# A change to a kernel

A Trainium2 kernel in raw Bass. Each change is traced through the code before it is run; then its result is given, and at the end why.

## The inputs

From the reference program:

~~~python
kernel_name = 'mk_cond_resid_d2_seqx_r8_15dd5c'
~~~

The reference program's inputs, by name, type and shape:

~~~text
x: float32 [128, 32, 512]
itok_B_0_2: int32 [128]
itok_B_78_3631: int32 [128]
L0_cond_W: float32 [512, 512]
L0_cond_lora_A: float32 [5, 512, 32]
L0_cond_lora_B_w: float32 [512, 32]
L1_cond_log_dt: float32 [32]
L1_cond_C: float32 [32, 64, 2]
L1_cond_log_A_real: float32 [32, 64]
L1_cond_A_imag: float32 [32, 64]
L1_cond_D: float32 [32]
~~~

## The kernel

This version passes the check below. Parts that the changes do not touch are left out, as marked.

~~~python
from contextlib import ExitStack
import math
import concourse.bass as bass
from concourse import mybir
F32 = mybir.dt.float32
F32R = mybir.dt.float32r
BF16 = mybir.dt.bfloat16
I32 = mybir.dt.int32
ALU = mybir.AluOpType
ACT = mybir.ActivationFunctionType
P = 128
H = 32
L = 512
CH = L // P
NLAB = 5
RANK = 32
LOW = (NLAB - 1) * RANK
LORA_SCALING = 0.5
NST = 64
LB = 32
LA = L // LB
HG = P // LA
NG = H // HG
PADK = P + L
GH = 4
GROUPS = H // GH
HALF = L // 2
# ... lines 28 to 35 stand in the diff
def conditioned_residual(nc, xt, idx, wt, a_lab, ab, log_dt, ssm, d_skip, out):
    ctx = ExitStack()
    with ctx:
        def sb(name, shape, dt=F32):
            return ctx.enter_context(nc.sbuf_tensor(name, shape, dt))
        def ps(name, shape):
            return ctx.enter_context(nc.psum_tensor(name, shape, F32))
        def sem(name):
            return ctx.enter_context(nc.semaphore(name))
        x_all = sb("x_all", [P, H, L])
        x_hi = sb("x_hi", [P, 2 * GH, L], F32R)
        x_lo = sb("x_lo", [P, 2 * GH, L], F32R)
        xs_hi = sb("xs_hi", [P, XR, L], F32R)
        xs_lo = sb("xs_lo", [P, XR, L], F32R)
# ... lines 50 to 64 stand in the diff
        idx_f = sb("idx_f", [P, 2, P])
        lab_neg = sb("lab_neg", [P, P])
# ... lines 67 to 73 stand in the diff
        d_at = sb("d_at", [P, H])
        ex = sb("ex", [P, 2, H])
        e_k = sb("e_k", [P, 2, H])
        e_r = sb("e_r", [P, 2, H])
        e_p = sb("e_p", [P, 2, H])
        e_i = sb("e_i", [P, 2, H], I32)
        half_a = sb("half_a", [P, H])
# ... lines 81 to 83 left out
        recip = sb("recip", [P, H])
        ramp_b = sb("ramp_b", [P, LB])
        ramp_a = sb("ramp_a", [P, LA])
        shift = sb("shift", [P, 2])
# ... lines 88 to 106 stand in the diff
        k_pst = ps("k_ps", [P, 2, L])
        k_ps = k_pst[:].rearrange("p b (g n) -> p (b g) n", n=HG * LB)
        y2_ps = [k_pst[:, 0, :], k_pst[:, 1, :]]
        fold_ps = [k_pst[:, 0, :], k_pst[:, 1, :], low_ps[:, 0, :], low_ps[:, 1, :]]
        x0_load = [sem(f"x0_load{c}") for c in range(CH)]
        x_load = [sem(f"x_load{g}") for g in range(1, GROUPS)]
# ... lines 113 to 125 left out
        b_lo_done = sem("b_lo_done")
        a_diffed = sem("a_diffed")
        a_hi_done = sem("a_hi_done")
        a_lo_done = sem("a_lo_done")
        folded = sem("folded")
        w_sum = sem("w_sum")
        w_hi_done = sem("w_hi_done")
        w_lo_done = sem("w_lo_done")
# ... lines 134 to 137 left out
        x_used = sem("x_used")
        low_done = sem("low_done")
        low_read = sem("low_read")
        lowst_hi = sem("lowst_hi")
        lowst_hi2 = sem("lowst_hi2")
        lowst_lo = sem("lowst_lo")
        y_done = sem("y_done")
        y_read = sem("y_read")
        pool_own = sem("pool_own")
        k_base = sem("k_base")
        k_args = sem("k_args")
        k_gains = sem("k_gains")
        k_funcs = sem("k_funcs")
        k_den = sem("k_den")
        k_recip = sem("k_recip")
        k_factors = sem("k_factors")
        k_fac_hi = sem("k_fac_hi")
        k_fac_lo = sem("k_fac_lo")
# ... lines 156 to 161 stand in the diff
        t_lo_done = sem("t_lo_done")
        y2_done = sem("y2_done")
        o_done = sem("o_done")
        block = ctx.enter_context(nc.Block())
        def f32(ap):
            return ap.bitcast(F32)
# ... lines 168 to 171 left out
        def cols(c):
            return slice(c * P, (c + 1) * P)
        def heads_of(g):
            return slice(GH * g, GH * g + GH)
        def buf_of(g):
            return slice(GH * (g % 2), GH * (g % 2) + GH)
        def split_count(g):
# ... lines 179 to 190 stand in the diff
                sp.dma_start(x_all[:, heads_of(g), :], xt[:, heads_of(g), :]).then_inc(x_load[g - 1], 16)
            sp.dma_start(ab_raw[:], ab).then_inc(ab_load, 16)
            for c in range(CH):
                sp.dma_start(x_all[:, 0:GH, cols(c)], xt[:, 0:GH, cols(c)]).then_inc(x0_load[c], 16)
            for half in range(2):
                rows = slice(NST * half, NST * half + NST)
                sp.dma_start(logs[rows, 1, :], ssm[:, 0, :]).then_inc(prm_load, 16)
                sp.dma_start(prm[rows, :, :], ssm[:, 1:4, :]).then_inc(prm_load, 16)
            sp.dma_start(logs[:, 0, :], log_dt.rearrange("(o h) -> o h", o=1).broadcast_to([P, H]))\
                .then_inc(prm_load, 16)
            sp.dma_start(d_all[:], d_skip.rearrange("(o h) -> o h", o=1).broadcast_to([P, H])).then_inc(prm_load, 16)
            load_x(1)
            sp.dma_start(idx_i[:], idx.rearrange("(o t) b -> o t b", o=1).broadcast_to([P, 2, P])).then_inc(idx_load, 16)
            for g in range(2, GROUPS):
                load_x(g)
            sp.wait_ge(consts, 3)
            sp.dma_start(k_pad[:, L:PADK], zeros[:]).then_inc(zeros_stored, 16)
            sp.wait_ge(k_out, 1)
            for j in range(HG):
                rows = k_pad[j:H:HG, 0:L].rearrange("g (a b) -> a g b", b=LB)
                sp.dma_start(rows, k_sb[LA * j:LA * j + LA, :, LB * j:LB * j + LB]).then_inc(k_stored, 16)
            sp.wait_ge(k_stored, 16 * HG)
            sp.wait_ge(zeros_stored, 16)
            def load_t(k):
                if k >= RAW:
# ... lines 216 to 221 stand in the diff
            for h in range(LAST):
                if AHEAD + h < H:
                    load_t(AHEAD + h)
                sp.wait_ge(o_done, h + 1)
                sp.dma_start(out[:, h, :], x_all[:, h, :]).then_inc(out_stored, 16)
            sp.wait_ge(o_done, H)
            sp.dma_start(out[:, LAST, HALF:L], x_all[:, LAST, HALF:L]).then_inc(out_stored, 16)
            sp.wait_ge(o_done, H + 1)
            sp.dma_start(out[:, LAST, 0:HALF], x_all[:, LAST, 0:HALF]).then_inc(out_stored, 16)
            sp.wait_ge(out_stored, 16 * (H + 1))
        @block.gpsimd
        def _(pool):
            own = [0]
            def step(ins):
                own[0] += 1
                ins.then_inc(pool_own, 1)
                pool.wait_ge(pool_own, own[0])
# ... lines 239 to 279 left out
            ts(e_i[:], e_k[:], 127.0, float(2 ** 23), ALU.add, ALU.mult)
# ... lines 281 to 283 left out
            tt(re_dta[:], dt, neg_re, ALU.mult)
            ts(re_dta[:], re_dta[:], -1.0, 0.0, ALU.mult, ALU.add)
            ts(half_a[:], re_dta[:], 0.5, 0.0, ALU.mult, ALU.add)
# ... lines 287 to 292 stand in the diff
            tt(T[0], neg_re, neg_re, ALU.mult)
            tt(T[1], a_im, a_im, ALU.mult)
            tt(T[0], T[0], T[1], ALU.add)
            ts(T[1], tanh, -1.0, 1.0, ALU.mult, ALU.add)
# ... lines 297 to 314 left out
            tt(T[9], T[8], T[9], ALU.add)
            tt(T[8], c_re, T[7], ALU.mult)
            tt(T[10], c_im, T[6], ALU.mult)
            tt(T[10], T[8], T[10], ALU.subtract)
            pool.wait_ge(k_recip, 1)
            ts(recip[:], recip[:], 2.0, 0.0, ALU.mult, ALU.add)
            tt(T[9], T[9], recip[:], ALU.mult)
# ... lines 322 to 327 stand in the diff
            for k in range(H):
                pool.wait_ge(t_hi_done, k + 1)
                if k >= TR:
                    pool.wait_ge(y2_done, k - TR + 1)
                g.tensor_tensor(t_lo[:, k % TR, :], t_raw[:, k % RAW, ::-1], f32(t_hi[:, k % TR, :]),
                                ALU.subtract).then_inc(t_lo_done, 1)
        @block.scalar
        def _(act):
            s = nc.scalar
            def load_w(c):
                act.dma_start(w_raw[:, c, :], wt[cols(c), :]).then_inc(w_load[c], 16)
            def split_chunk_hi(c):
                act.wait_ge(x0_load[c], 16)
                s.copy(x_hi[:, 0:GH, cols(c)], x_all[:, 0:GH, cols(c)]).then_inc(x_hi_done, 1)
# ... lines 342 to 346 left out
            act.dma_start(a_raw[:], a_lab).then_inc(a_load, 16)
# ... lines 348 to 350 left out
            s.copy(a_hi[:], a_diff[:]).then_inc(a_hi_done, 1)
            act.wait_ge(ab_load, 16)
            s.mul(b_stack[:], ab_raw[0:3 * RANK, P:P + L], LORA_SCALING).then_inc(b_hi_done, 1)
            def split_x_hi(g, pair):
                act.wait_ge(x_load[g - 1], 16)
                if g >= 2:
                    act.wait_ge(x_used, g - 1)
                b, h = GH * (g % 2) + 2 * pair, GH * g + 2 * pair
# ... lines 359 to 365 stand in the diff
                s.copy(low_stack[2 * RANK:3 * RANK, g % 2, :], sel).then_inc(lowst_hi2, 1)
            def evict(g, i):
                act.wait_ge(y_done, CH * g + i + 1)
                d = chunk_order(g)[i]
# ... lines 370 to 377 stand in the diff
                act.wait_ge(t_load[k % RAW], 16 * (k // RAW + 1))
                if k >= TR:
                    act.wait_ge(y2_done, k - TR + 1)
                s.copy(t_hi[:, k % TR, :], t_raw[:, k % RAW, ::-1]).then_inc(t_hi_done, 1)
            def ahead(h):
# ... lines 383 to 430 stand in the diff
            mm = nc.tensor.matmul
            pe.wait_ge(warm_zero, 1)
            for _ in range(WARM):
                mm(low_ps[:, 0, :], warm[:, 0:P], warm[:], start=True, stop=True)
            pe.wait_ge(consts, 2)
            for c in range(CH):
                mm(fold_ps[c][:, cols(c)], ident[:], ident2[:], start=True, stop=False, skip_group_check=True)
            pe.wait_ge(ab_load, 16)
            for c in range(CH):
                r = slice(RANK * c, RANK * c + RANK)
                mm(fold_ps[c], ab_raw[r, 0:P], ab_raw[r, P:P + L], start=False, stop=True,
                   skip_group_check=True).then_inc(folded, 1)
            def moving(t, g, c):
                return t[:, buf_of(g), cols(c)]
            def by_head(o):
                return o.rearrange("p (h b) -> p h b", b=P)
# ... lines 447 to 456 left out
            def times_b(g, d):
                pe.wait_ge(lowst_hi2, g + 1)
                pe.wait_ge(lowst_lo, g + 1)
                mm(y_bank(g, d), b_stack[:, cols(d)], low_stack[:, g % 2, :], start=False, stop=True,
                   skip_group_check=True).then_inc(y_done, 1)
            def chunk(c):
                pe.wait_ge(x_hi_done, c + 1)
                for d in range(CH):
                    if c > 0 or d % 2 == 0:
                        pe.wait_ge(w_hi_done, c + 2 if c > 0 else d // 2 + 1)
                    mm(by_head(y_ps[:, d, :]), w_hi[:, c, cols(d)], moving(x_hi, 0, c), start=(c == 0), stop=False,
                       skip_group_check=True)
                pe.wait_ge(x_lo_done, c + 1)
                for d in range(CH):
                    mm(by_head(y_ps[:, d, :]), w_hi[:, c, cols(d)], moving(x_lo, 0, c), start=False, stop=False,
                       skip_group_check=True)
                pe.wait_ge(w_lo_done, c + 1)
                for d in range(CH):
                    last = mm(by_head(y_ps[:, d, :]), w_lo[:, c, cols(d)], moving(x_hi, 0, c), start=False, stop=False,
                              skip_group_check=True)
                return last
            def low_group(g):
# ... lines 479 to 482 left out
                for c in range(CH):
                    last = low(g, c)
                last.then_inc(low_done, 1)
            def base_of(g, d):
# ... lines 487 to 492 left out
                for c in range(CH):
                    last = base(g, d, c)
                return last
            def k_matmuls():
                pe.wait_ge(k_fac_hi, 1)
                pe.wait_ge(k_fac_lo, 1)
                pe.wait_ge(y_read, CH + 2)
                for n in range(NG):
                    o = k_ps[:, n, :]
                    rows = slice(NQ + n * HG * LA, NQ + (n + 1) * HG * LA)
                    at = slice(n * HG * LB, (n + 1) * HG * LB)
                    mm(o, fac_hi[:, rows], fac_hi[:, at], start=True, stop=False, skip_group_check=True)
                    mm(o, fac_lo[:, rows], fac_hi[:, at], start=False, stop=False, skip_group_check=True)
                    last = mm(o, fac_hi[:, rows], fac_lo[:, at], start=False, stop=True, skip_group_check=True)
                last.then_inc(k_product, 1)
            def blocks(o, h, lag, first, n, ends):
                b, u = h % XR, h % TR
                x = slice((first - lag) * P, (first - lag + n) * P)
                mm(o, t_hi[:, u, cols(lag)], xs_hi[:, b, x], start=(lag == 0), stop=False, skip_group_check=True)
                mm(o, t_lo[:, u, cols(lag)], xs_hi[:, b, x], start=False, stop=False, skip_group_check=True)
                return mm(o, t_hi[:, u, cols(lag)], xs_lo[:, b, x], start=False, stop=ends, skip_group_check=True)
            def wait_head(h):
                pe.wait_ge(xs_hi_done, h + 1)
                pe.wait_ge(xs_lo_done, h + 1)
                pe.wait_ge(t_hi_done, h + 1)
                pe.wait_ge(t_lo_done, h + 1)
                if h >= 2:
# ... lines 520 to 527 stand in the diff
            chunk(2)
            pe.wait_ge(a_hi_done, 1)
            pe.wait_ge(a_lo_done, 1)
            pe.wait_ge(x_hi_done, CH)
            pe.wait_ge(x_lo_done, CH)
            pe.wait_ge(w_sum, CH + 1)
            for c in range(CH):
                last = low(0, c)
            last.then_inc(low_done, 1)
            chunk(3).then_inc(x_used, 1)
# ... lines 538 to 541 left out
            pe.wait_ge(b_lo_done, 1)
            for d in chunk_order(0):
                times_b(0, d)
            base_of(1, 2)
# ... lines 546 to 571 stand in the diff
                first = max(2, lag)
                last = blocks(y2_ps[1][:, first * P:L], LAST, lag, first, CH - first, lag == CH - 1)
            last.then_inc(y2_done, 1)
            pe.wait_ge(o_done, LAST)
            for lag in range(2):
                last = blocks(y2_ps[0][:, lag * P:HALF], LAST, lag, lag, 2 - lag, lag == 1)
            last.then_inc(y2_done, 1)
        @block.vector
        def _(dve):
            v = nc.vector
            own = [0]
            def step(ins):
                own[0] += 1
                ins.then_inc(dve_own, 1)
                dve.wait_ge(dve_own, own[0])
            def split_chunk(c):
# ... lines 588 to 595 left out
                dve.wait_ge(w_hi_done, c + 2)
                v.tensor_tensor(w_lo[:, c, :], w_raw[:, c, :], f32(w_hi[:, c, :]), ALU.subtract)\
                    .then_inc(w_lo_done, 1)
            v.memset(warm[:], 0.0).then_inc(warm_zero, 1)
            mid, lo = slice(RANK, 2 * RANK), slice(2 * RANK, 3 * RANK)
            for c in range(CH):
                split_chunk(c)
                if c == 2:
                    dve.wait_ge(a_load, 16)
                    v.tensor_tensor(a_diff[:].rearrange("p c (n r) -> p c n r", r=RANK), a_raw[:, :, 1:NLAB, :],
                                    a_raw[:, :, 0:1, :].to_broadcast([P, CH, NLAB - 1, RANK]),
                                    ALU.subtract).then_inc(a_diffed, 1)
            dve.wait_ge(a_hi_done, 1)
            v.tensor_tensor(a_lo[:], a_diff[:], f32(a_hi[:]), ALU.subtract).then_inc(a_lo_done, 1)
# ... lines 610 to 615 stand in the diff
            step(v.tensor_copy(idx_f[:], idx_i[:]))
            step(v.tensor_scalar(lab_neg[:], lab_f, 0.0, float(NLAB), ALU.is_lt, ALU.mult))
            step(v.tensor_tensor(lab_f, lab_f, lab_neg[:], ALU.add))
            step(v.tensor_scalar(lab_f, lab_f, 0.0, float(NLAB - 1), ALU.max, ALU.min))
            step(v.tensor_scalar(lab_mask[:], lab_f, lab_of[:], None, ALU.is_equal))
            def split_x_lo(g, pair):
                dve.wait_ge(x_hi_done, split_count(g - 1) + pair + 1)
                b, h = GH * (g % 2) + 2 * pair, GH * g + 2 * pair
                v.tensor_tensor(x_lo[:, b:b + 2, :], x_all[:, h:h + 2, :], f32(x_hi[:, b:b + 2, :]),
                                ALU.subtract).then_inc(x_lo_done, 1)
            def select_low(g):
                dve.wait_ge(low_done, g + 1)
                if g > 0:
                    dve.wait_ge(lowst_hi2, g)
                    dve.wait_ge(lowst_lo, g)
                for q in range(NLAB - 1):
                    rows = slice(q * RANK, (q + 1) * RANK)
                    v.copy_predicated(
                        low_sel[:], lab_mask[rows, :].unsqueeze(1).to_broadcast([RANK, GH, P]),
                        low_ps[rows, g % 2, :].rearrange("p (h b) -> p h b", b=P)).then_inc(low_read, 1)
                    dve.wait_ge(low_read, (NLAB - 1) * g + q + 1)
                if g == 1:
                    split_x_lo(2, 0)
                dve.wait_ge(lowst_hi, g + 1)
                v.tensor_tensor(low_stack[mid, g % 2, :], low_sel[:].rearrange("r h b -> r (h b)"),
                                f32(low_stack[0:RANK, g % 2, :]), ALU.subtract).then_inc(lowst_lo, 1)
            def split_xs_lo(h):
                dve.wait_ge(xs_hi_done, h + 1)
                v.tensor_tensor(xs_lo[:, h % XR, :], x_all[:, h, :], f32(xs_hi[:, h % XR, :]),
                                ALU.subtract).then_inc(xs_lo_done, 1)
# ... lines 646 to 674 left out
            def k_scale():
                dve.wait_ge(k_gains, 1)
                q, cu, cv = phase[:, Q_AT:U_AT], phase[:, U_AT:V_AT], phase[:, V_AT:S_AT]
                def by_head(o, col):
                    o = o.rearrange("p (h n) -> p h n", n=LA)
                    tt(o, o, col.unsqueeze(2).to_broadcast([P, H, LA]), ALU.mult)
                tt(q, q, mag[:, 0:NQ], ALU.mult)
                tt(cu, cu, mag[:, NQ:NQ + NP], ALU.mult)
                tt(cv, cv, mag[:, NQ:NQ + NP], ALU.mult)
                by_head(cu, tmp[:, 9, :])
                by_head(cv, tmp[:, 10, :])
                v.tensor_tensor(cu, cu, cv, ALU.add).then_inc(k_factors, 1)
            mask = len_mask[:].rearrange("p d b -> p (d b)")
            def merge(h):
                if h + LEAD < H:
# ... lines 690 to 727 stand in the diff
                v.copy_predicated(x_all[:, LAST, c], mask[:, c], y2_ps[1 - n][:, c]).then_inc(o_done, 1)
def kernel(x, itok_B_0_2, itok_B_78_3631, L0_cond_W, L0_cond_lora_A, L0_cond_lora_B_w,
           L1_cond_log_dt, L1_cond_C, L1_cond_log_A_real, L1_cond_A_imag, L1_cond_D):
# ... lines 731 to 756 left out
~~~

## The check

Each version is built for the chip and then run in the instruction-level simulator with its race detector on. The run must end, and the outputs must be finite and agree with the reference within bounds. A version can fail by a data race, a semaphore race, a deadlock, NaN or inf, wrong values, a read of memory that it has not written, or a refusal by the build. The simulator fills memory that was never written with NaN and refuses most reads of bytes that still belong to an earlier tile.

## Change 1, to the kernel above

~~~diff
--- before.py
+++ after.py
@@ -28,8 +28,8 @@
 RAW, TR, XR, LEAD = 4, 5, 4, 3
 WARM = 7
 ACT_KGEN, DVE_KGEN, PE_KGEN = 3, 3, 5
-MASK_GROUP = 5
-BETWEEN = {}
+PAIRS = (6,)
+FIRST = PAIRS[0]
 ROUND = 1.5 * 2.0 ** 23
 LN2_HI = 0.693145751953125
 LN2_LO = 1.42860682030941723e-6
@@ -50,15 +50,22 @@
         w_raw = sb("w_raw", [P, CH, L])
         w_hi = sb("w_hi", [P, CH, L], F32R)
         w_lo = sb("w_lo", [P, CH, L], F32R)
-        a_raw = sb("a_raw", [P, CH, NLAB, RANK])
-        a_diff = sb("a_diff", [P, CH, LOW])
         a_hi = sb("a_hi", [P, CH, LOW], F32R)
         a_lo = sb("a_lo", [P, CH, LOW], F32R)
-        ab_raw = sb("ab_raw", [P, P + L])
+        a_sum_hi = sb("a_sum_hi", [P, 2, LOW], F32R)
+        a_sum_lo = sb("a_sum_lo", [P, 2, LOW], F32R)
+        b_diff = sb("b_diff", [3 * RANK, HALF], F32R)
         b_stack = sb("b_stack", [3 * RANK, L], F32R)
         low_sel = sb("low_sel", [RANK, GH, P])
         low_stack = sb("low_stack", [3 * RANK, 2, L], F32R)
-        warm = sb("warm", [P, L], BF16)
+        with ExitStack() as starting:
+            a_raw = starting.enter_context(nc.sbuf_tensor("a_raw", [P, CH, NLAB, RANK], F32))
+            a_diff = starting.enter_context(nc.sbuf_tensor("a_diff", [P, CH, LOW], F32))
+            ab_raw = starting.enter_context(nc.sbuf_tensor("ab_raw", [P, P + L], F32))
+            warm = starting.enter_context(nc.sbuf_tensor("warm", [P, L], BF16))
+        xe_hi = sb("xe_hi", [P, GH, HALF], F32R)
+        xe_lo = sb("xe_lo", [P, GH, HALF], F32R)
+        a_sum = a_raw[:].rearrange("p c n r -> p (c n r)")[:, 0:2 * LOW].rearrange("p (c m) -> p c m", m=LOW)
         ident = sb("ident", [P, P], BF16)
         ident2 = sb("ident2", [P, P], BF16)
         idx_i = sb("idx_i", [P, 2, P], I32)
@@ -67,7 +74,6 @@
         lab_of = sb("lab_of", [P, 1])
         lab_mask = sb("lab_mask", [P, P], I32)
         l_iota = sb("l_iota", [P, CH])
-        len_mask = sb("len_mask", [P, CH, P], I32)
         logs = sb("logs", [P, 2, H])
         prm = sb("prm", [P, 3, H])
         d_all = sb("d_all", [P, H])
@@ -88,19 +94,21 @@
         sign = sb("sign", [P, 1])
         NQ, NP = H * LB, H * LA
         Q_AT, U_AT, V_AT, S_AT = 0, NQ, NQ + NP, NQ + 2 * NP
-        fac_hi = sb("fac_hi", [P, NQ + NP], F32R)
-        fac_lo = sb("fac_lo", [P, NQ + NP], F32R)
-        k_sb = sb("k_sb", [P, NG, HG * LB])
         zeros = sb("zeros", [H, P])
+        s_hi = sb("s_hi", [P, 3, 2, HALF], F32R)
         with ExitStack() as early:
-            def sb_early(name, shape):
-                return early.enter_context(nc.sbuf_tensor(name, shape, F32))
-            phase = sb_early("phase", [P, NQ + 2 * NP + 2 * H])
-            whole = sb_early("whole", [P, NQ + 2 * NP + 2 * H])
-            mag = sb_early("mag", [P, NQ + NP])
+            phase = early.enter_context(nc.sbuf_tensor("phase", [P, NQ + 2 * NP + 2 * H], F32))
+            fac_hi = early.enter_context(nc.sbuf_tensor("fac_hi", [P, NQ + NP], F32R))
+            fac_lo = early.enter_context(nc.sbuf_tensor("fac_lo", [P, NQ + NP], F32R))
         t_hi = sb("t_hi", [P, TR, L], F32R)
         t_lo = sb("t_lo", [P, TR, L], F32R)
         t_raw = w_raw
+        with ExitStack() as early:
+            whole = early.enter_context(nc.sbuf_tensor("whole", [P, NQ + 2 * NP + 2 * H], F32))
+            mag = early.enter_context(nc.sbuf_tensor("mag", [P, NQ + NP], F32))
+        s_lo = sb("s_lo", [P, 3, 2, HALF], F32R)
+        k_sb = sb("k_sb", [P, NG, HG * LB])
+        len_mask = sb("len_mask", [P, CH, P], I32)
         k_pad = nc.dram_tensor("k_pad", (H, PADK), F32).ap()
         y_ps = ps("y_ps", [P, CH, L])
         low_ps = ps("low_ps", [P, 2, L])
@@ -156,6 +164,22 @@
         k_product = sem("k_product")
         k_copied = sem("k_copied")
         k_out = sem("k_out")
+        a_summed = sem("a_summed")
+        a_sum_hi_done = sem("a_sum_hi_done")
+        a_sum_lo_done = sem("a_sum_lo_done")
+        b_diffed = sem("b_diffed")
+        b_diff_hi_done = sem("b_diff_hi_done")
+        b_diff_lo_done = sem("b_diff_lo_done")
+        s_sum = sem("s_sum")
+        s_hi_done = sem("s_hi_done")
+        s_lo_done = sem("s_lo_done")
+        x_sum = sem("x_sum")
+        op_hi_done = sem("op_hi_done")
+        op_lo_done = sem("op_lo_done")
+        x11_lo_done = sem("x11_lo_done")
+        m_done = sem("m_done")
+        alpha_read = sem("alpha_read")
+        mixed = sem("mixed")
         xs_hi_done = sem("xs_hi_done")
         xs_lo_done = sem("xs_lo_done")
         t_hi_done = sem("t_hi_done")
@@ -179,12 +203,52 @@
             return CH + 2 * g
         def w_parts(c):
             return ((1, slice(0, HALF)), (2, slice(HALF, L))) if c == 0 else ((c + 2, slice(0, L)),)
-        def heads_between(g):
-            at = sum(sum(BETWEEN[i]) for i in BETWEEN if i < g)
-            a, b, c = BETWEEN.get(g, (0, 0, 0))
-            return range(at, at + a), range(at + a, at + a + b), range(at + a + b, at + a + b + c)
-        TAIL = sum(sum(n) for n in BETWEEN.values())
         LAST = H - 1
+        fst, snd = slice(0, HALF), slice(HALF, L)
+        w11, w12 = w_raw[:, 0:2, fst], w_raw[:, 2:4, fst]
+        w21, w22 = w_raw[:, 0:2, snd], w_raw[:, 2:4, snd]
+        s_raw = [w22, w11, w21, w12]
+        s_high = [s_hi[:, 0, :, :], s_hi[:, 1, :, :], s_hi[:, 2, :, :], w_hi[:, 0:2, snd]]
+        s_low = [s_lo[:, 0, :, :], s_lo[:, 1, :, :], s_lo[:, 2, :, :], w_lo[:, 0:2, snd]]
+        def raw_of(i, name):
+            heads = heads_of(PAIRS[i] + (name in ("T3", "X12", "X22", "T2")))
+            return x_all[:, heads, fst if name in ("X11", "T1", "X12", "T3") else snd]
+        def in_ring(t, at):
+            return t[:, at:at + 2, :].rearrange("p s (h c) -> p (s h) c", c=HALF)
+        buf_a, buf_b = buf_of(0), buf_of(1)
+        place = {"R0": (in_ring(xs_hi, 0), in_ring(xs_lo, 0)), "R1": (in_ring(xs_hi, 2), in_ring(xs_lo, 2)),
+                 "E": (xe_hi[:], xe_lo[:]),
+                 "A0": (x_hi[:, buf_a, fst], x_lo[:, buf_a, fst]), "A1": (x_hi[:, buf_a, snd], x_lo[:, buf_a, snd]),
+                 "B0": (x_hi[:, buf_b, fst], x_lo[:, buf_b, fst]), "B1": (x_hi[:, buf_b, snd], x_lo[:, buf_b, snd])}
+        follows = {"X11": "X11", "X22": "T2", "X21": "T1", "T3": "T3", "T2": "X21", "T4": "X22", "T1": "T4"}
+        places = [{"X11": "R0", "X21": "R1", "X22": "E", "T3": "A0", "T2": "A1", "T4": "B0", "T1": "B1"}]
+        for _ in PAIRS[1:]:
+            places.append({name: places[-1][follows[name]] for name in follows})
+        def hi_of(i, name):
+            return place[places[i][name]][0]
+        def lo_of(i, name):
+            return place[places[i][name]][1]
+        op_order = ("X11", "X21", "X22", "T3", "T2", "T4", "T1")
+        sum_order = ("T1", "T3", "T2", "T4")
+        m_order = ("M1", "M6", "M5", "M7", "M2", "M3", "M4")
+        mix_order = ("U2", "U3", "C22", "C12", "C21")
+        used_by = {"X11": "M1", "X21": "M2", "X22": "M3", "T4": "M4", "T1": "M5", "T2": "M6", "T3": "M7"}
+        def hi_at(i, name):
+            return 7 * i + op_order.index(name) + 1
+        def lo_at(i, name):
+            return 6 * i + op_order.index(name)
+        def sum_at(i, name):
+            return 4 * i + sum_order.index(name) + 1
+        def m_at(i, name, banks=2):
+            return 14 * i + 2 * m_order.index(name) + banks
+        def mix_at(i, name, banks=2):
+            return 10 * i + 2 * mix_order.index(name) + banks
+        def ring_user(at):
+            i = len(PAIRS) - 1
+            return m_at(i, next(used_by[name] for name in used_by if places[i][name] == at))
+        alpha = [k_pst[:, 0, :], k_pst[:, 1, :]]
+        beta = [y_ps[:, 0, :], y_ps[:, 1, :]]
+        gamma = [y_ps[:, 2, :], y_ps[:, 3, :]]
         @block.sync
         def _(sp):
             def load_x(g):
@@ -216,6 +280,7 @@
                     sp.wait_ge(t_lo_done, k - RAW + 1)
                 window = bass.AP(k_pad.tensor, k * PADK, [[1, P], [1, L]])
                 sp.dma_start(t_raw[:, k % RAW, :], window).then_inc(t_load[k % RAW], 16)
+            sp.wait_ge(s_lo_done, 4)
             AHEAD = RAW + TR - 2
             for k in range(AHEAD):
                 load_t(k)
@@ -287,6 +352,36 @@
             tt(turns[:], a_im, dt, ALU.mult)
             ts(turns[:], turns[:], 1.0 / (2.0 * math.pi), 0.0, ALU.mult, ALU.add)
             g.nop().then_inc(k_base, 1)
+            pool.wait_ge(w_hi_done, CH + 1)
+            pool.wait_ge(w_lo_done, CH)
+            g.tensor_tensor(w22, w21, w22, ALU.add).then_inc(s_sum, 1)
+            pool.wait_ge(s_sum, 1)
+            g.tensor_tensor(w21, w21, w11, ALU.subtract).then_inc(s_sum, 1)
+            pool.wait_ge(s_sum, 2)
+            g.tensor_tensor(w11, w22, w11, ALU.subtract).then_inc(s_sum, 1)
+            pool.wait_ge(s_sum, 3)
+            g.tensor_tensor(w12, w12, w11, ALU.subtract).then_inc(s_sum, 1)
+            def split_s_lo(n):
+                pool.wait_ge(s_hi_done, n + 1)
+                g.tensor_tensor(s_low[n], s_raw[n], f32(s_high[n]), ALU.subtract).then_inc(s_lo_done, 1)
+            def sums(i):
+                x11, x12, x21, x22 = [raw_of(i, name) for name in ("X11", "X12", "X21", "X22")]
+                pool.wait_ge(op_hi_done, hi_at(i, "X11"))
+                g.tensor_tensor(lo_of(i, "X11"), x11, f32(hi_of(i, "X11")), ALU.subtract).then_inc(x11_lo_done, 1)
+                pool.wait_ge(x_load[PAIRS[i]], 16)
+                pool.wait_ge(x11_lo_done, i + 1)
+                g.tensor_tensor(x11, x12, x11, ALU.subtract).then_inc(x_sum, 1)
+                pool.wait_ge(x_sum, sum_at(i, "T1"))
+                g.tensor_tensor(x12, x12, x22, ALU.subtract).then_inc(x_sum, 1)
+                pool.wait_ge(x_sum, sum_at(i, "T3"))
+                pool.wait_ge(op_lo_done, lo_at(i, "X22"))
+                g.tensor_tensor(x22, x22, x11, ALU.subtract).then_inc(x_sum, 1)
+                pool.wait_ge(x_sum, sum_at(i, "T2"))
+                g.tensor_tensor(x21, x21, x22, ALU.subtract).then_inc(x_sum, 1)
+            sums(0)
+            pool.wait_ge(k_args, 1)
+            for n in range(3):
+                split_s_lo(n)
             pool.wait_ge(k_funcs, 3)
             tanh, sin_half, sin_one = half_a[:], phase[:, S_AT:S_AT + H], phase[:, S_AT + H:]
             T = [tmp[:, i, :] for i in range(12)]
@@ -322,6 +417,9 @@
             ts(T[9], T[9], sign[:], 1.0, ALU.mult, ALU.mult)
             tt(T[10], T[10], recip[:], ALU.mult)
             g.nop().then_inc(k_gains, 1)
+            split_s_lo(3)
+            for i in range(1, len(PAIRS)):
+                sums(i)
             pool.wait_ge(k_copied, 1)
             at_zero = k_sb[:].rearrange("p n (j b) -> p n j b", b=LB)[:, :, :, LB - 1]
             g.tensor_tensor(at_zero, at_zero, d_at[:].rearrange("p (n j) -> p n j", j=HG), ALU.add).then_inc(k_out, 1)
@@ -359,7 +457,9 @@
                 s.copy(x_hi[:, b:b + 2, :], x_all[:, h:h + 2, :]).then_inc(x_hi_done, 1)
             def stack_low(g):
                 act.wait_ge(low_read, (NLAB - 1) * (g + 1))
-                if g >= 2:
+                if g - 2 >= FIRST:
+                    act.wait_ge(m_done, m_at((g - 2 - FIRST) // 2, "M4" if g in PAIRS else "M3"))
+                elif g >= 2:
                     act.wait_ge(y_done, CH * (g - 1))
                 sel = low_sel[:].rearrange("r h b -> r (h b)")
                 s.copy(low_stack[0:RANK, g % 2, :], sel).then_inc(lowst_hi, 1)
@@ -370,8 +470,15 @@
                 s.copy(x_all[:, heads_of(g), cols(d)], y_bank(g, d).rearrange("p (h b) -> p h b", b=P))\
                     .then_inc(y_read, 1)
             def split_xs_hi(h):
-                act.wait_ge(y_read, CH * (h // GH + 1))
-                if h >= XR:
+                if h < GH * FIRST:
+                    act.wait_ge(y_read, CH * (h // GH + 1))
+                else:
+                    i = (h // GH - FIRST) // 2
+                    act.wait_ge(alpha_read, 4 * i + 4)
+                    act.wait_ge(mixed, mix_at(i, "C21"))
+                if h < XR:
+                    act.wait_ge(m_done, ring_user("R0" if h < 2 else "R1"))
+                else:
                     act.wait_ge(y2_done, h - XR + 1)
                 s.copy(xs_hi[:, h % XR, :], x_all[:, h, :]).then_inc(xs_hi_done, 1)
             def split_t_hi(k):
@@ -383,48 +490,104 @@
                 if h + LEAD < H:
                     split_t_hi(h + LEAD)
                     split_xs_hi(h + LEAD)
-            first = min(BETWEEN, default=GROUPS - 1)
-            for g in range(GROUPS):
+            def split_op_hi(i, name):
+                if name in sum_order:
+                    act.wait_ge(x_sum, sum_at(i, name))
+                if i > 0:
+                    act.wait_ge(m_done, m_at(i - 1, used_by[follows[name]]))
+                elif name in sum_order:
+                    act.wait_ge(x_used, FIRST - (name in ("T3", "T2")))
+                s.copy(hi_of(i, name), raw_of(i, name)).then_inc(op_hi_done, 1)
+            def k_functions():
+                act.wait_ge(k_args, 1)
+                s.activation(half_a[:], half_a[:], ACT.Tanh).then_inc(k_funcs, 1)
+                s.activation(mag[:], mag[:], ACT.Exp).then_inc(k_funcs, 1)
+                s.activation(phase[:], phase[:], ACT.Sin, scale=2.0 * math.pi).then_inc(k_funcs, 1)
+            def k_factors_hi():
+                act.wait_ge(k_factors, 1)
+                s.copy(fac_hi[:], phase[:, 0:NQ + NP]).then_inc(k_fac_hi, 1)
+            def copy_k():
+                act.wait_ge(k_product, 1)
+                s.copy(k_sb[:], k_ps).then_inc(k_copied, 1)
+            for g in range(FIRST):
                 if g == 0:
                     split_x_hi(1, 0)
                     split_x_hi(1, 1)
-                elif 1 < g < GROUPS - 1:
+                elif 1 < g < FIRST - 1:
                     split_x_hi(g + 1, 0)
                     split_x_hi(g + 1, 1)
+                if g == 2:
+                    for n in range(3):
+                        act.wait_ge(s_sum, 4)
+                        s.copy(s_high[n], s_raw[n]).then_inc(s_hi_done, 1)
+                    act.wait_ge(x_load[FIRST - 1], 16)
+                    split_op_hi(0, "X11")
+                    split_op_hi(0, "X21")
+                    act.wait_ge(a_summed, 1)
+                    s.copy(a_sum_hi[:], a_sum).then_inc(a_sum_hi_done, 1)
+                    act.wait_ge(b_diffed, 1)
+                    s.mul(b_diff[:], ab_raw[0:3 * RANK, P:P + HALF], LORA_SCALING).then_inc(b_diff_hi_done, 1)
+                if g == FIRST - 1:
+                    split_op_hi(0, "T3")
+                    split_op_hi(0, "T2")
                 if g != 1:
                     stack_low(g)
+                if g == 2:
+                    act.wait_ge(x_load[FIRST], 16)
+                    act.wait_ge(a_sum_lo_done, 1)
+                    act.wait_ge(b_diff_lo_done, 1)
+                    split_op_hi(0, "X22")
                 if g == 0:
                     split_x_hi(2, 0)
                     split_x_hi(2, 1)
                     stack_low(1)
-                if g == ACT_KGEN:
-                    act.wait_ge(k_args, 1)
-                    s.activation(half_a[:], half_a[:], ACT.Tanh).then_inc(k_funcs, 1)
-                    s.activation(mag[:], mag[:], ACT.Exp).then_inc(k_funcs, 1)
-                after_1, after_2, after_3 = heads_between(g)
                 evict(g, 0)
                 evict(g, 1)
+                if g == ACT_KGEN:
+                    k_functions()
                 if g == PE_KGEN:
-                    act.wait_ge(k_factors, 1)
-                    s.copy(fac_hi[:], phase[:, 0:NQ + NP]).then_inc(k_fac_hi, 1)
-                if g == ACT_KGEN:
-                    s.activation(phase[:], phase[:], ACT.Sin, scale=2.0 * math.pi).then_inc(k_funcs, 1)
-                if g == first:
+                    k_factors_hi()
+                evict(g, 2)
+                if g == PE_KGEN:
+                    copy_k()
+                evict(g, 3)
+            for i, g in enumerate(PAIRS):
+                heads_a = heads_of(g)
+                split_op_hi(i, "T4")
+                split_op_hi(i, "T1")
+                if i == 0:
+                    s.copy(s_high[3], s_raw[3]).then_inc(s_hi_done, 1)
+                if g == PE_KGEN + 1 and i > 0:
+                    copy_k()
+                stack_low(g)
+                act.wait_ge(op_lo_done, lo_at(i, "T4"))
+                for d in range(2):
+                    act.wait_ge(m_done, m_at(i, "M1", d + 1))
+                    s.copy(x_all[:, heads_a, cols(2 + d)], alpha[d].rearrange("p (h b) -> p h b", b=P))\
+                        .then_inc(alpha_read, 1)
+                stack_low(g + 1)
+                if i + 1 < len(PAIRS):
+                    act.wait_ge(x_load[g + 2], 16)
+                    split_op_hi(i + 1, "X11")
+                if g == PE_KGEN - 1:
+                    k_factors_hi()
+                if i + 1 == len(PAIRS):
                     for h in range(LEAD):
                         split_t_hi(h)
-                        split_xs_hi(h)
-                for h in after_1:
-                    ahead(h)
-                evict(g, 2)
-                for h in after_2:
-                    ahead(h)
-                if g == PE_KGEN:
-                    act.wait_ge(k_product, 1)
-                    s.copy(k_sb[:], k_ps).then_inc(k_copied, 1)
-                evict(g, 3)
-                for h in after_3:
-                    ahead(h)
-            for h in range(TAIL, H):
+                        if h < 2:
+                            split_xs_hi(h)
+                act.wait_ge(op_lo_done, lo_at(i, "T1"))
+                for d in range(2):
+                    act.wait_ge(m_done, m_at(i, "M2", d + 1))
+                    s.copy(x_all[:, heads_a, cols(d)], alpha[d].rearrange("p (h b) -> p h b", b=P))\
+                        .then_inc(alpha_read, 1)
+                if i + 1 < len(PAIRS):
+                    act.wait_ge(x_load[g + 1], 16)
+                    for name in ("X21", "X22", "T3", "T2"):
+                        split_op_hi(i + 1, name)
+            for h in range(2, LEAD):
+                split_xs_hi(h)
+            for h in range(H):
                 ahead(h)
         @block.tensor
         def _(pe):
@@ -520,8 +683,13 @@
                     pe.wait_ge(o_done, h - 1)
             def pass2(h):
                 wait_head(h)
-                for lag in range(CH):
-                    last = blocks(y2_ps[h % 2][:, lag * P:L], h, lag, lag, CH - lag, lag == CH - 1)
+                o, b, u = y2_ps[h % 2], h % XR, h % TR
+                near, far = cols(0), cols(CH - 1)
+                for t, x in ((t_hi, xs_hi), (t_lo, xs_hi), (t_hi, xs_lo)):
+                    mm(o, t[:, u, near], x[:, b, :], start=(t is t_hi and x is xs_hi), stop=False, skip_group_check=True)
+                    mm(o[:, far], t[:, u, far], x[:, b, near], start=False, stop=False, skip_group_check=True)
+                for lag in (1, 2):
+                    last = blocks(o[:, lag * P:L], h, lag, lag, CH - lag, lag == 2)
                 last.then_inc(y2_done, 1)
             chunk(0)
             chunk(1)
@@ -546,26 +714,115 @@
             base_of(1, 3).then_inc(x_used, 1)
             for d in range(CH):
                 times_b(1, d)
-            for g in range(2, GROUPS):
-                after_1, after_2, after_3 = heads_between(g)
+            for g in range(2, FIRST):
                 low_group(g)
                 base_of(g, 0)
                 base_of(g, 1)
                 times_b(g, 0)
                 times_b(g, 1)
-                for h in after_1:
-                    pass2(h)
                 base_of(g, 2)
                 times_b(g, 2)
-                for h in after_2:
-                    pass2(h)
                 base_of(g, 3).then_inc(x_used, 1)
                 if g == PE_KGEN:
                     k_matmuls()
                 times_b(g, 3)
-                for h in after_3:
-                    pass2(h)
-            for h in range(TAIL, LAST):
+            def three(o, wh, wl, x, xl, start, stop):
+                mm(o, wh, x, start=start, stop=False, skip_group_check=True)
+                mm(o, wl, x, start=False, stop=False, skip_group_check=True)
+                return mm(o, wh, xl, start=False, stop=stop, skip_group_check=True)
+            def low_of(g, first, stop, wh, wl, i, name):
+                o = by_head(low_ps[:, g % 2, :])
+                for c in range(2):
+                    last = three(o, wh[:, c, :], wl[:, c, :], hi_of(i, name)[:, :, cols(c)],
+                                 lo_of(i, name)[:, :, cols(c)], first and c == 0, stop and c == 1)
+                return last
+            def product(o, d, wh, wl, i, name, start):
+                for c in range(2):
+                    last = three(by_head(o[d]), wh[:, c, cols(d)], wl[:, c, cols(d)], hi_of(i, name)[:, :, cols(c)],
+                                 lo_of(i, name)[:, :, cols(c)], start and c == 0, False)
+                return last
+            def plus_b(o, d, b, g):
+                return mm(o[d], b, low_stack[:, g % 2, :], start=False, stop=True, skip_group_check=True)
+            def wait_op(i, name):
+                pe.wait_ge(op_hi_done, hi_at(i, name))
+                if name != "X11":
+                    pe.wait_ge(op_lo_done, lo_at(i, name))
+            def wait_low(g):
+                pe.wait_ge(lowst_hi2, g + 1)
+                pe.wait_ge(lowst_lo, g + 1)
+            w11_hi, w11_lo = w_hi[:, 0:2, fst], w_lo[:, 0:2, fst]
+            w12_hi, w12_lo = w_hi[:, 2:4, fst], w_lo[:, 2:4, fst]
+            w22_hi, w22_lo = w_hi[:, 2:4, snd], w_lo[:, 2:4, snd]
+            def pair(i):
+                g = PAIRS[i]
+                pe.wait_ge(x11_lo_done, i + 1)
+                wait_op(i, "X21")
+                pe.wait_ge(low_read, (NLAB - 1) * (g - 1))
+                low_of(g, True, False, a_hi[:, 0:2, :], a_lo[:, 0:2, :], i, "X11")
+                low_of(g, False, True, a_hi[:, 2:4, :], a_lo[:, 2:4, :], i, "X21").then_inc(low_done, 1)
+                wait_op(i, "X22")
+                if i == 0:
+                    pe.wait_ge(a_sum_hi_done, 1)
+                    pe.wait_ge(a_sum_lo_done, 1)
+                pe.wait_ge(low_read, (NLAB - 1) * g)
+                low_of(g + 1, True, False, a_sum_hi[:], a_sum_lo[:], i, "X22")
+                wait_op(i, "T3")
+                low_of(g + 1, False, True, a_hi[:, 0:2, :], a_lo[:, 0:2, :], i, "T3").then_inc(low_done, 1)
+                if g == PE_KGEN + 1:
+                    pe.wait_ge(k_copied, 1)
+                elif i == 0:
+                    pe.wait_ge(y_read, CH + 2)
+                if i > 0:
+                    pe.wait_ge(alpha_read, 4 * i)
+                for d in range(2):
+                    product(alpha, d, w11_hi, w11_lo, i, "X11", True).then_inc(m_done, 1)
+                wait_op(i, "T2")
+                pe.wait_ge(s_hi_done, 3)
+                pe.wait_ge(s_lo_done, 3)
+                for d in range(2):
+                    if i > 0:
+                        pe.wait_ge(mixed, mix_at(i - 1, "C21", d + 1))
+                    else:
+                        pe.wait_ge(y_read, CH * (FIRST - 1) + d + 1)
+                    product(beta, d, s_high[1], s_low[1], i, "T2", True).then_inc(m_done, 1)
+                wait_op(i, "T1")
+                for d in range(2):
+                    if i > 0:
+                        pe.wait_ge(mixed, mix_at(i - 1, "C12", d + 1))
+                    else:
+                        pe.wait_ge(y_read, CH * (FIRST - 1) + d + 3)
+                    product(gamma, d, s_high[0], s_low[0], i, "T1", True)
+                    if d == 0:
+                        wait_low(g + 1)
+                    plus_b(gamma, d, b_stack[:, cols(2 + d)], g + 1).then_inc(m_done, 1)
+                for d in range(2):
+                    pe.wait_ge(mixed, mix_at(i, "U2", d + 1))
+                    product(beta, d, s_high[2], s_low[2], i, "T3", False).then_inc(m_done, 1)
+                for d in range(2):
+                    pe.wait_ge(alpha_read, 4 * i + d + 1)
+                    product(alpha, d, w12_hi, w12_lo, i, "X21", False)
+                    plus_b(alpha, d, b_stack[:, cols(d)], g).then_inc(m_done, 1)
+                if i == 0:
+                    pe.wait_ge(s_hi_done, 4)
+                    pe.wait_ge(s_lo_done, 4)
+                    pe.wait_ge(b_diff_hi_done, 1)
+                    pe.wait_ge(b_diff_lo_done, 1)
+                for d in range(2):
+                    pe.wait_ge(mixed, mix_at(i, "C22", d + 1))
+                    product(gamma, d, s_high[3], s_low[3], i, "X22", False)
+                    plus_b(gamma, d, b_diff[:, cols(d)], g + 1).then_inc(m_done, 1)
+                for d in range(2):
+                    pe.wait_ge(mixed, mix_at(i, "U3", d + 1))
+                    product(beta, d, w22_hi, w22_lo, i, "T4", False)
+                    plus_b(beta, d, b_stack[:, cols(2 + d)], g).then_inc(m_done, 1)
+            for i in range(len(PAIRS)):
+                pair(i)
+                if PAIRS[i] == PE_KGEN - 1:
+                    pe.wait_ge(alpha_read, 4 * i + 4)
+                    k_matmuls()
+            for h in range(LAST):
+                if h < 2:
+                    pe.wait_ge(alpha_read, 4 * len(PAIRS) - 1 + h)
                 pass2(h)
             wait_head(LAST)
             for lag in range(CH):
@@ -610,6 +867,11 @@
             dve.wait_ge(b_hi_done, 1)
             v.scalar_tensor_tensor(b_stack[lo, :], ab_raw[lo, P:P + L], LORA_SCALING, f32(b_stack[lo, :]),
                                    ALU.mult, ALU.subtract).then_inc(b_lo_done, 1)
+            dve.wait_ge(a_lo_done, 1)
+            v.tensor_tensor(a_sum, a_diff[:, 0:2, :], a_diff[:, 2:4, :], ALU.add).then_inc(a_summed, 1)
+            dve.wait_ge(b_lo_done, 1)
+            v.tensor_tensor(ab_raw[0:3 * RANK, P:P + HALF], ab_raw[0:3 * RANK, P:P + HALF],
+                            ab_raw[0:3 * RANK, P + HALF:P + L], ALU.subtract).then_inc(b_diffed, 1)
             dve.wait_ge(idx_load, 16)
             dve.wait_ge(consts, 5)
             lab_f, len_f = idx_f[:, 0, :], idx_f[:, 1, :]
@@ -690,38 +952,89 @@
                     split_xs_lo(h + LEAD)
                 dve.wait_ge(y2_done, h + 1)
                 v.copy_predicated(x_all[:, h, :], mask, y2_ps[h % 2]).then_inc(o_done, 1)
-            first = min(BETWEEN, default=GROUPS - 1)
-            for g in range(GROUPS):
+            def split_op_lo(i, name):
+                dve.wait_ge(op_hi_done, hi_at(i, name))
+                v.tensor_tensor(lo_of(i, name), raw_of(i, name), f32(hi_of(i, name)), ALU.subtract)\
+                    .then_inc(op_lo_done, 1)
+            def k_factors_lo():
+                dve.wait_ge(k_fac_hi, 1)
+                v.tensor_tensor(fac_lo[:], phase[:, 0:NQ + NP], f32(fac_hi[:]), ALU.subtract).then_inc(k_fac_lo, 1)
+            def length_mask():
+                for d in range(CH):
+                    step(v.tensor_scalar(len_mask[:, d, :], len_f, l_iota[:, d:d + 1], None, ALU.is_gt))
+            for g in range(FIRST):
                 if g == 0:
                     split_x_lo(1, 0)
                     split_x_lo(1, 1)
                 select_low(g)
                 if g == 1:
                     split_x_lo(2, 1)
-                elif 1 < g < GROUPS - 1:
+                elif 1 < g < FIRST - 1:
                     split_x_lo(g + 1, 0)
                     split_x_lo(g + 1, 1)
-                if g == MASK_GROUP:
-                    for d in range(CH):
-                        step(v.tensor_scalar(len_mask[:, d, :], len_f, l_iota[:, d:d + 1], None, ALU.is_gt))
                 if g == 1:
                     k_phases()
                 if g == 2:
+                    split_op_lo(0, "X21")
+                    dve.wait_ge(a_sum_hi_done, 1)
+                    v.tensor_tensor(a_sum_lo[:], a_sum, f32(a_sum_hi[:]), ALU.subtract).then_inc(a_sum_lo_done, 1)
+                    dve.wait_ge(b_diff_hi_done, 1)
+                    v.scalar_tensor_tensor(b_diff[lo, :], ab_raw[lo, P:P + HALF], LORA_SCALING, f32(b_diff[lo, :]),
+                                           ALU.mult, ALU.subtract).then_inc(b_diff_lo_done, 1)
                     k_wraps()
+                    split_op_lo(0, "X22")
                 if g == DVE_KGEN:
                     k_reciprocal()
                 if g == DVE_KGEN + 1:
                     k_scale()
                 if g == PE_KGEN:
-                    dve.wait_ge(k_fac_hi, 1)
-                    v.tensor_tensor(fac_lo[:], phase[:, 0:NQ + NP], f32(fac_hi[:]), ALU.subtract).then_inc(k_fac_lo, 1)
-                if g == first:
-                    for h in range(LEAD):
+                    k_factors_lo()
+                    length_mask()
+                if g == FIRST - 1:
+                    split_op_lo(0, "T3")
+                    split_op_lo(0, "T2")
+            for i, g in enumerate(PAIRS):
+                a, b = heads_of(g), heads_of(g + 1)
+                def mix(d, o, p, bank, m):
+                    dve.wait_ge(m_done, m_at(i, m, d + 1))
+                    v.tensor_tensor(o, p, bank[d].rearrange("p (h b) -> p h b", b=P), ALU.add).then_inc(mixed, 1)
+                split_op_lo(i, "T4")
+                split_op_lo(i, "T1")
+                select_low(g)
+                select_low(g + 1)
+                for d in range(2):
+                    dve.wait_ge(alpha_read, 4 * i + d + 1)
+                    mix(d, x_all[:, b, cols(d)], x_all[:, a, cols(2 + d)], beta, "M6")
+                if g == PE_KGEN - 1:
+                    k_scale()
+                for d in range(2):
+                    mix(d, x_all[:, b, cols(2 + d)], x_all[:, a, cols(2 + d)], beta, "M7")
+                for d in range(2):
+                    dve.wait_ge(mixed, mix_at(i, "U3", d + 1))
+                    u3 = x_all[:, b, cols(2 + d)]
+                    mix(d, u3, u3, gamma, "M5")
+                if g == PE_KGEN - 1:
+                    k_factors_lo()
+                    length_mask()
+                if i + 1 < len(PAIRS):
+                    split_op_lo(i + 1, "X21")
+                    split_op_lo(i + 1, "X22")
+                else:
+                    for h in range(2):
                         split_xs_lo(h)
-                for heads in heads_between(g):
-                    for h in heads:
-                        merge(h)
-            for h in range(TAIL, LAST):
+                for d in range(2):
+                    u2 = x_all[:, b, cols(d)]
+                    mix(d, u2, u2, gamma, "M3")
+                if i + 1 < len(PAIRS):
+                    split_op_lo(i + 1, "T3")
+                for d in range(2):
+                    m1 = x_all[:, a, cols(2 + d)]
+                    mix(d, m1, m1, beta, "M4")
+                if i + 1 < len(PAIRS):
+                    split_op_lo(i + 1, "T2")
+            for h in range(2, LEAD):
+                split_xs_lo(h)
+            for h in range(LAST):
                 merge(h)
             for n, c in enumerate((slice(HALF, L), slice(0, HALF))):
                 dve.wait_ge(y2_done, H + n)
~~~

### Trace

1. The diff in order:
- Constants: `PAIRS = (6,)`, `FIRST = 6`; MASK_GROUP and BETWEEN go.
- SBUF: `a_raw, a_diff, ab_raw, warm` move into a scope that closes; `xe_hi, xe_lo` follow it. `a_sum*`, `b_diff`, `s_hi` are added.
- SBUF: scope `phase, fac_hi, fac_lo` closes before `t_hi, t_lo`; scope `whole, mag` closes before `s_lo, k_sb, len_mask`.
- Sixteen semaphores; index helpers; banks alpha = `k_pst`, beta/gamma = `y_ps`.
- SP waits `s_lo_done` 4 before any `load_t`.
- Pool: weight sums, X sums, `split_s_lo`. ACT: operand splits, M1/C11 copies. PE: `pair`, a new `pass2`. DVE: `a_sum`, `b_diff`, operand lows, mixes; the length mask stays at group 5.

2. Algebra. Pool forms S1 in w22, w21-w11 = -S3 in w21, S2 = S1-w11 in w11, S4 = w12-S2 in w12. X sums: T1 in x11, x12-x22 = -T3 in x12, T2 in x22, x21-T2 = -T4 in x21. M7 has two minus signs and comes out positive; M4 comes out negative, so `mix(..., beta, "M4")` with ADD gives C21 = U3 - M4. Gamma holds M5 plus the second-half B term for C22, then gains M3 and `b_diff` (first minus second) for C12. Low rank for group 7: A1(x12-x22) + (A1+A2)x22. All consistent.

3. Counts for i=0. PE order M1,M6,M5,M7,M2,M3,M4 equals `m_order`, two increments each, 14 in all. ACT hi order X11,X21,X22 (g=2), T3,T2 (g=5), T4,T1 equals `op_order`. DVE lows run in the same order without X11, whose low Pool writes under `x11_lo_done`. Mixed: U2,U3,C22,C12,C21, ten. `low_done` reaches 7 and 8 in `pair`, matching `select_low(6)` and `(7)`.

4. Can ACT group 2 deadlock? It waits `s_sum` 4 (Pool, after `k_base`, `w_hi_done` 5, `w_lo_done` 4), then `a_summed` and `b_diffed`, issued by DVE before its groups. X22 waits `a_sum_lo_done` and `b_diff_lo_done`; DVE issues these after X21 low, needing `op_hi_done` 2, `a_sum_hi_done` 1 and `b_diff_hi_done` 1. Pool's `sums(0)` then waits `op_lo_done` 2, which DVE gives after `k_wraps`. No cycle in the printed lines. In the pair, ACT's `alpha_read` 1,2 wait on M1, `stack_low(7)` follows, and M5 waits on that; M1 does not. Closed.

5. Starting scope: 2560+2048+2560+1024 = 8192 B; `xe_hi`+`xe_lo` = 8192 B. Does X22 destroy live bytes? The hi copy waits `a_sum_lo_done` and `b_diff_lo_done`, the last readers of `a_sum` and `ab_raw`; the low write waits `op_hi_done` 3. PE's fold reads precede; where DVE waits on `folded` is left out.

6. Banks. Alpha at g=6 waits `k_copied` 1, so `k_ps` is drained. Beta and gamma wait `y_read` 20+d+1 and 20+d+3. M7 waits U2's read of beta, M2 waits `alpha_read`, M3 waits C22, M4 waits U3. The skill's PSUM page says the start matmul clears bits over the whole bank; each bank's `start=True` is its first full-width one and the rest accumulate. `pass2` starts with a 512-column near matmul, so the far block at `o[:, far]` adds correctly. `pass2(0)` waits `alpha_read` 3, the second read of bank 0; `pass2(1)` waits 4.

7. Operand buffers. T3,T2 go into x_hi buffer 0 after `x_used` 5 (group 4); T4,T1 into buffer 1 after 6. `s_high[3]` replaces w21's hi after T1's wait on 6, so group 5's base is done. `split_xs_hi(0)` waits `m_done` 2 (M1), and head 2 waits 10 (M2). Closed.

8. The later overlays, in bytes per partition. NQ = 1024, NP = 512. `phase` = 2112*4 = 8448; `fac_hi` and `fac_lo` = 1536*4 = 6144 each. From the scope's base: phase 0-8448, fac_hi 8448-14592, fac_lo 14592-20736. After the scope closes, `t_hi` and `t_lo` take 2*10240 = 20480, so the next scope's `whole` starts at 20480, and `s_lo` does too after that closes. Is 20480-20736 shared by fac_lo and s_lo? Yes: the last 64 floats of `fac_lo` and the first 64 of `s_lo`, that is `s_lo[:, 0, 0, 0:64]`.

9. When are those bytes live? Pool writes `s_low[0]` after `pool.wait_ge(k_args, 1)`, before `pool.wait_ge(k_funcs, 3)`. The chain then runs `k_gains`, DVE `k_scale` at g=4, `k_factors`, ACT `fac_hi`, and DVE at g=5: `v.tensor_tensor(fac_lo[:], phase[:, 0:NQ + NP], f32(fac_hi[:]), ALU.subtract)`, the whole 1536 columns. So columns 1472-1535 of fac_lo land on `s_lo[:,0,0,0:64]` after Pool wrote it. Nothing rewrites `s_low[0]`.

10. The reader: M5, `product(gamma, d, s_high[0], s_low[0], i, "T1", True)`. At c=0, d=0 the stationary is `s_low[0][:, 0, 0:128]`, half of it fac_lo. PE runs this after `k_matmuls`, which waits `k_fac_lo` 1, so the order is fixed: Pool write, DVE overwrite, PE read. This points to wrong data rather than a race. `k_matmuls` itself reads intact fac_lo.

11. Part of the remaining overlap: `s_lo` 20480-26624 lies in whole, dead at `k_args` as far as printed; `k_sb` covers whole's tail and mag's head, written after `k_product`; `len_mask` lies in mag, written at g=5 after `k_scale`. These close.

12. Size of the error. The true S1 low residuals for 64 output columns and 128 inputs are replaced by residuals of kernel factors. Both the correction is lost and unrelated terms are added, into C22 and C12 of groups 6 and 7 (128 rows of weights times T1). The kernel splits every F32R product in three, which suggests a bound tighter than one F32R product. The bytes are finite. A simulator keyed on tensor ownership might refuse the read first, but the bytes were written, by address.

13. Weighing: step 10 is certain on every schedule; no deadlock or race was found before it. The doubt is whether the residual-sized error stays within bounds. The forecast is wrong values in heads 28-31, output rows 0-63 and 256-319, carried on by the second pass.

Verdict before the run: it gives wrong values (chance of passing: 30 in 100).

### Result

The version read memory that it had not written, or went out of bounds.

~~~text
RuntimeError: Attempt to read data for sbuf tensor s_lo (id: 63) accessed memory that's potentially conflicting with
  - fac_lo (line 102, 
~~~

## Trying a fix

Steps 8 to 10 found this fault: the message's read is of `s_lo` (id 63), and the conflicting owner is `fac_lo` (line 102), where the text is cut. A repair must keep `s_lo` inside `whole` but off fac_lo's tail; reordering `mag`, `whole` and their successors supplies both.

~~~diff
--- before.py
+++ after.py
@@ -105,9 +105,9 @@
         t_raw = w_raw
         with ExitStack() as early:
+            mag = early.enter_context(nc.sbuf_tensor("mag", [P, NQ + NP], F32))
             whole = early.enter_context(nc.sbuf_tensor("whole", [P, NQ + 2 * NP + 2 * H], F32))
-            mag = early.enter_context(nc.sbuf_tensor("mag", [P, NQ + NP], F32))
-        s_lo = sb("s_lo", [P, 3, 2, HALF], F32R)
         k_sb = sb("k_sb", [P, NG, HG * LB])
         len_mask = sb("len_mask", [P, CH, P], I32)
+        s_lo = sb("s_lo", [P, 3, 2, HALF], F32R)
         k_pad = nc.dram_tensor("k_pad", (H, PADK), F32).ap()
         y_ps = ps("y_ps", [P, CH, L])
~~~

`k_sb` takes 20480-24576, `len_mask` 24576-26624 and `s_lo` 26624-32768, exactly from whole's start. Fac_lo's tail now meets only `mag`, read earlier by `k_scale`, and `k_sb`, written after `k_product`. `len_mask` follows mag's last read. The scope still ends at 35072, so no space is added. The main risk is a second fault in the later products or the second pass, which the first run never reached; the printed waits there close. Chance of passing: 85 in 100.

The patched version passed the check.

The run confirms that the new order ends the refusal and that the later products and second pass hold; the patched version was not run on a chip. The patch cures the fault, gives up nothing and needs no further mending in the printed lines. "A repair must keep `s_lo` inside `whole`" is too strong: bytes that no live tensor holds would also do. That `whole` is dead by `k_args` rests on left-out lines.

## Why change 1 failed

Tensors may share the bytes that a closed scope gives back only where every read of what one of them wrote comes before another writes there. Either tensor may come first: `mag` is declared after `fac_lo`, and the patched version lets them share bytes, because `k_scale` has read `mag` before `fac_lo` is written. The rule comes from the stated check, which refuses most reads of bytes that belong to another tensor. Before the change `fac_lo` stood outside any closing scope, so no later tensor shared its bytes.

A chip would be harmed too (not run): the addresses really coincide, and M5 would take factor residuals as weights.

The trace in hindsight. Steps 8 to 10 found the cause. Step 12 went wrong: "A simulator keyed on tensor ownership might refuse the read first, but the bytes were written, by address." It assumed that a write by any tensor clears the read. The check as printed refuses most reads of bytes that still belong to an earlier tile. The refusal comes at the read, before any output is compared, so wrong values could not be reported first. The forecast in step 13 and the verdict named wrong values for the same reason, and were false in that.

Step 12 also puts the damage in "C22 and C12 of groups 6 and 7". Both are written through `x_all[:, b, ...]` with `b` the heads of group 7, so only heads 28-31 are hit, as step 13 says. The trace named no second fault, and the patched version showed none.

To carry over. When a closed scope's bytes are reused by later tensors, add up both sides in bytes and order the writes and reads of every overlapping pair. If another tensor wrote the bytes last, the simulator refuses most reads of them before wrong values are compared.
